# A change to a kernel

A Trainium2 kernel in raw Bass. Each change is traced through the code before it is run; then its result is given, and at the end why.

## The inputs

From the reference program:

~~~python
kernel_name = 'mk_gnn_resnorm_d4_gnn_r32_e9d445'
~~~

The reference program's inputs, by name, type and shape:

~~~text
x: float32 [50000, 128]
src: int32 [25000]
dst: int32 [25000]
edge_attr_64: float32 [25000, 64]
edge_weight: float32 [25000]
L0_gnn_W_fc: float32 [128, 128]
L0_gnn_w_attn: float32 [16]
L0_gnn_bias: float32 [128]
L1_gnn_W_src: float32 [128, 128]
L1_gnn_W_dst: float32 [128, 128]
L1_gnn_attn: float32 [8, 16]
L1_gnn_W_out: float32 [128, 128]
L1_gnn_b_out: float32 [128]
L1_gnn_gamma: float32 [128]
L1_gnn_beta: float32 [128]
L2_gnn_Ws: float32 [3, 128, 128]
L2_gnn_att_src: float32 [3, 128]
L2_gnn_att_dst: float32 [3, 128]
L2_gnn_bias: float32 [3, 128]
L3_gnn_W1: float32 [320, 256]
L3_gnn_b1: float32 [256]
L3_gnn_W2: float32 [256, 128]
L3_gnn_b2: float32 [128]
~~~

## The kernel

This version passes the check below. Parts that the changes do not touch are left out, as marked.

~~~python
import concourse.bass as bass
from concourse import mybir
from contextlib import ExitStack
fp32 = mybir.dt.float32
i32 = mybir.dt.int32
bf16 = mybir.dt.bfloat16
ALU = mybir.AluOpType
ACT = mybir.ActivationFunctionType
AX = mybir.AxisListType
P = 128
N_NODES = 50000
N_EDGES = 25000
D = 128
HEADS = 8
HD = D // HEADS
J = -(-N_EDGES // P)
SLOTS = P * J
ET = 4
EG = J // ET
NT = 8
# ... lines 21 to 23 left out
EXT = D + 2
ROWS = SLOTS + N_NODES
# ... lines 26 to 30 left out
PAIRS = EG // 2
class Chain:
    def __init__(self, eng, sem):
        self.base = sem.base if isinstance(sem, From) else 0
        self.sem = sem.sem if isinstance(sem, From) else sem
        self.eng, self.off, self.n = eng, self.base, 0
    def start(self, g, per, shift=0):
        self.off, self.n, self.per = g * per + (shift + self.base), 0, per
    def finish(self):
        assert self.n == self.per, (self.n, self.per)
    def inc(self, ins):
        self.n += 1
        ins.then_inc(self.sem, 1)
    def sync(self):
        hold(self.eng, self.sem, self.off + self.n)
    def fused(self):
        self.eng.wait_ge(self.sem, self.off + self.n)
    def link(self, ins):
        self.inc(ins)
        self.sync()
class From:
    def __init__(self, sem, base):
        self.sem, self.base = sem, base
def hold(eng, sem, value):
    if isinstance(sem, From):
        sem, value = sem.sem, value + sem.base
    eng.wait_ge(sem, value)
    if not isinstance(value, int):
        eng.nop(nofuse=True)
def load_store(load, store, eng):
    load(0, 0, 0, True)
    load(1, 1, 0, True)
    for g in range(2):
        store(g, g, 0, True)
        load(g + 2, g, 1, False)
    with eng.Fori(1, PAIRS - 1) as t:
        for b in range(2):
            store(t * 2 + b, b, t, False)
            load(t * 2 + b + 2, b, t + 1, False)
    store(EG - 3, 0, PAIRS - 1, False)
    load(EG - 1, 0, PAIRS, False)
    store(EG - 2, 1, PAIRS - 1, False)
    store(EG - 1, 0, PAIRS, False)
def skewed(eng, parts, n=2):
    top = max(lag for _, lag in parts)
    start = -(-(top + n) // n) * n
    assert EG % n == 1
    def one(s):
        for part, lag in parts:
            g = s - lag
            if 0 <= g < EG:
                part(g, g % n, g // n, g < n)
    for s in range(start):
        one(s)
    with eng.Fori(start // n, EG // n) as t:
        for q in range(n):
            for part, lag in parts:
                b = (q - lag) % n
                part(t * n + (q - lag), b, t + (q - lag - b) // n, False)
    for s in range(EG - 1, EG + top):
        one(s)
def groups(eng, body):
    body(0, 0, 0, True)
    body(1, 1, 0, True)
    with eng.Fori(1, PAIRS) as t:
        body(t * 2, 0, t, False)
        body(t * 2 + 1, 1, t, False)
    body(EG - 1, 0, PAIRS, False)
def build(nc, x, src, dst, ew, ea, w0t, w_attn, bias0, w_src, w_dst, attn, w_out, b_out, gamma, beta,
          w2, a_src, a_dst, b2, w31, b31, w32, b32, out):
    ctx = ExitStack()
    with ctx:
# ... lines 103 to 106 left out
        def two(name):
            return [sem(f"{name}{b}") for b in range(2)]
# ... lines 109 to 112 left out
        t1 = dram("t1", (ROWS, D))
        x2s = [dram(f"x2s{m}", (SLOTS, D)) for m in range(3)]
        t2 = [dram(f"t2_{m}", (ROWS, EXT)) for m in range(3)]
        t3 = dram("t3", (ROWS, D))
        acc = dram("acc", (N_NODES + P, D))
# ... lines 118 to 121 left out
        tri = sb("tri", [P, P])
# ... lines 123 to 125 left out
        src_f = sb("src_f", [P, J])
# ... lines 127 to 141 left out
        gsrc = sb("gsrc", [P, J], i32)
        gdst = sb("gdst", [P, J], i32)
# ... lines 144 to 147 left out
        cur = sb("cur", [P, 2, ET], i32)
        cur2 = sb("cur2", [P, 2, ET], i32)
# ... lines 150 to 168 left out
        H = sb("H", [P, J, EXT])
        S = sb("S", [P, HEADS, J])
        F = sb("F", [P, HEADS, J])
        B = sb("B", [P, HEADS, J])
        colv = sb("colv", [P, HEADS])
# ... lines 174 to 181 left out
        bufa = sb("bufa", [P, 2, NT, D])
        bufb = sb("bufb", [P, 2, NT, D])
        bufc = sb("bufc", [P, NT, D])
        bufd = sb("bufd", [P, NT, D])
        bufT = sb("bufT", [P, 2, NT, D])
        trow = sb("trow", [P, 3, NT, EXT])
        gbuf = sb("gbuf", [P, 2, ET, EXT])
        av = bufb[:, 0, 0:6, :].rearrange("p (m t) f -> p m t f", m=3)
        w0a = bufd[:, 2, :]
        eab = trow[:, 0:2, :, :].rearrange("p b r e -> p b (r e)")[:, :, 0:ET * 64].rearrange(
            "p b (j f) -> p b j f", f=64)
        eaT = trow[0:64, 2, :, :].rearrange("p r e -> p (r e)")[:, 0:ET * P]
        srep = bufd[:, ET:2 * ET, :]
        cnt = sb("cnt", [P, ET])
# ... lines 196 to 198 left out
        spare = sb("spare", [P, 1])
# ... lines 200 to 205 left out
        Hflat = H[:, :, :].rearrange("p j e -> p (j e)")
        n_dense = [0]
        def dense_buf(n):
            at = n_dense[0]
            n_dense[0] += n * NT * D
# ... lines 211 to 216 stand in the diff
        def bc(ap, n):
            return ap.unsqueeze(1).broadcast_to([P, n, D])
        def rows4(ap, g):
            return ap[0:SLOTS, :].rearrange("(p j) w -> p j w", p=P)[:, bass.ds(g * ET, ET), :]
        def node_rows(ap, g, off=0, parts=P):
            return ap[bass.ds(off + g * (P * NT), parts * NT), :].rearrange("(p r) w -> p r w", r=NT)
# ... lines 223 to 228 left out
        s_scat = two("s_slots_scattered")
        s_gmap = two("s_rows_looked_up")
        K6, K5 = range(6), range(5)
        s_ga = [two(f"s_gathered{k}_") for k in K6]
        s_idx = sem("s_indices_copied")
        at = [0]
        def idx(n):
            at[0] += n * EG
            return From(s_idx, at[0] - n * EG)
        gi0, s_scq, s_mapq, gi1, gi2, gi3, gi4, s_asq, gi5 = (idx(n) for n in (2, 2, 2, 2, 1, 1, 1, 1, 2))
        s_gi = [gi0, gi1, gi2, gi3, gi4, gi5]
# ... lines 240 to 242 left out
        s_he = [sem(f"s_h_kept{k}") for k in K5]
        s_sv = [sem(f"s_scored{k}") for k in (0, 1)]
        s_xst = two("s_x0dst_stored")
        s_sm = [sem(f"s_softmax{k}") for k in K5]
        s_moved, s_exp, s_scan = sem("s_softmax_moved"), sem("s_softmax_exp"), sem("s_scanned")
        s_smp = [From(s_moved, n) for n in (0, 5, 10, 16, 22)]
        s_sme = [From(s_exp, n) for n in (0, 1, 2, 4, 6)]
        s_b = [From(s_scan, k * SCAN) for k in K5]
        CLD = [16, 16, 32, 32, 48]
        s_slots_in = two("s_slots_loaded")
        s_cl = [[From(s_slots_in[b], (PAIRS + 1 - b) * sum(CLD[:k])) for b in range(2)] for k in K5]
        s_agg = [sem(f"s_aggregated{k}") for k in K5]
        s_y = {k: sem(f"s_slot_y{k}") for k in (1, 4)}
        s_z = sem("s_slot_z")
        s_xo = [sem(f"s_slot_out{k}") for k in K5]
        s_sg = {k: sem(f"s_slot_sigmoid{k}") for k in (2, 3, 4)}
        s_ct = {k: sem(f"s_slot_turned{k}") for k in (1, 2, 3)}
        s_ce = {k: sem(f"s_slot_T_kept{k}") for k in (1, 2, 3)}
        s_cm = {k: sem(f"s_slot_rows{k}") for k in (1, 2, 3)}
        s_cr = {k: sem(f"s_slot_rows_kept{k}") for k in (1, 2, 3)}
# ... lines 263 to 269 stand in the diff
        s_da_ = sem("s_dense_a")
        s_dtt = sem("s_dense_t")
        s_A = [sem(f"s_dense_A{n}") for n in range(5)]
        s_Bm = [sem(f"s_dense_B{m}") for m in range(3)]
# ... lines 274 to 280 left out
        s_dx1 = two("s_x1_stored")
        s_dx3 = two("s_x3_stored")
        s_dt2 = [sem(f"s_t2_stored{m}") for m in range(3)]
        s_el = two("s_edge_attr_loaded")
        s_ma = sem("s_message_act")
        s_mp = sem("s_message_pe")
        s_mv = sem("s_message_dve")
        s_add = sem("s_messages_added")
        s_fl = [sem(f"s_final_loaded{b}") for b in range(4)]
        s_fs = [sem(f"s_final_stored{b}") for b in range(4)]
# ... lines 291 to 298 stand in the diff
        DA1, DA2, DA3, DA4 = 2 * NT, 1 + NT + 2 * NT, NT + 2 + 2 * NT, NT
        DB = [1, 1, 2 + 2 * NT]
        mark = {}
        block = ctx.enter_context(nc.Block())
# ... lines 303 to 305 left out
        def _(dve):
            v = nc.vector
            c = Chain(dve, s_vset)
# ... lines 309 to 313 left out
            c.inc(v.tensor_copy(src_f[:], src_i[:]))
# ... lines 315 to 340 left out
            c.inc(v.tensor_copy(bufc[:, 0, :], kf.broadcast_to([P, P])))
            c.inc(v.tensor_copy(bufc[:, 1, :], kl.broadcast_to([P, P])))
            c.sync()
            mark["rep"] = c.n
# ... lines 345 to 396 left out
            def softmax(k):
# ... lines 398 to 408 left out
                else:
                    dve.wait_ge(s_he[k], EG)
                    dve.wait_ge(s_cr[k - 1], EG * 4)
# ... lines 412 to 463 left out
            def scan_messages(k, cs):
# ... lines 465 to 481 left out
                mark[f"cf{k}"] = c.n
# ... lines 483 to 493 left out
            def slot_update(k):
                def quad(t, b):
                    return t[:, b * ET:(b + 1) * ET, :]
                def aggregate(g, b, r, first):
                    c = Chain(dve, s_agg[k])
                    c.start(g, AGG[k])
                    hold(dve, s_cl[k][b], r * CLD[k] + CLD[k])
                    for i in range(ET):
                        hj = H[:, bass.ds(g * ET + i, 1), 0:D].rearrange("p a f -> p (a f)")
                        c.inc(v.scalar_tensor_tensor(hj, Cf[:, 0:D], firstm[:, bass.ds(g * ET + i, 1)], hj, ALU.mult, ALU.add))
                    c.sync()
                    if k >= 2:
                        for i in range(ET):
                            hj = H[:, bass.ds(g * ET + i, 1), 0:D].rearrange("p a f -> p (a f)")
                            c.inc(v.scalar_tensor_tensor(hj, gbuf[:, b, i, 0:D], es[:, bass.ds(g * ET + i, 1)], hj,
# ... lines 509 to 513 left out
                    hg = H[:, bass.ds(g * ET, ET), 0:D]
                    to = quad(bufc, b)
                    if heads[k] == 1:
                        c.inc(v.tensor_tensor(to, hg, B[:, 0, bass.ds(g * ET, ET)].unsqueeze(2).broadcast_to([P, ET, D]), ALU.mult))
                    else:
                        c.inc(v.tensor_tensor(to.rearrange("p j (h f) -> p j h f", f=HD),
                                              hg.rearrange("p j (h f) -> p j h f", f=HD),
                                              B[:, :, bass.ds(g * ET, ET)].rearrange("p h j -> p j h").unsqueeze(3).broadcast_to([P, ET, HEADS, HD]),
                                              ALU.mult))
                    if k == 0:
                        c.sync()
                        c.link(v.tensor_tensor(to, to, bufa[:, b, 0:ET, :], ALU.add))
                        c.inc(v.tensor_tensor(to, to, bc(bias_bc[:], ET), ALU.add))
                        stats(c, lambda i: bufc[:, b * ET + i, :], ET, 0, b)
# ... lines 528 to 534 stand in the diff
                    c = Chain(dve, s_xo[k])
                    c.start(g, ET)
                    hold(dve, s_rc[0], g * 2 + 2)
                    hold(dve, s_agg[0], g * AGG[0] + AGG[0])
                    stored_before(g, b, r, first)
                    scale(c, lambda i: bufc[:, b * ET + i, :], lambda i: bufb[:, b, i, :], ET, 0, b)
                    c.finish()
                def y1(g, b, r, first):
                    c = Chain(dve, s_y[1])
# ... lines 544 to 547 left out
                    c.inc(v.tensor_tensor(quad(bufd, b), PS[2][:, :].rearrange("p (j f) -> p j f", f=D),
                                          bufa[:, b, 0:ET, :], ALU.add))
                    stats(c, lambda i: bufd[:, b * ET + i, :], ET, 0, b)
                    c.finish()
                def z1(g, b, r, first):
                    c = Chain(dve, s_z)
                    c.start(g, Z1)
                    c.inc(v.tensor_tensor(bufa[:, b, ET:2 * ET, :], bufa[:, b, 0:ET, :], bc(bet_bc[:], ET), ALU.add))
                    hold(dve, s_rc[1], g * 2 + 2)
                    hold(dve, s_y[1], g * (1 + 2 * ET) + 1 + 2 * ET)
                    scale(c, lambda i: bufd[:, b * ET + i, :], lambda i: bufd[:, b * ET + i, :], ET, 0, b)
                    c.sync()
                    c.link(v.tensor_tensor(quad(bufd, b), quad(bufd, b), bc(gam_bc[:], ET), ALU.mult))
                    if not first:
                        hold(dve, s_xo[1], g * ET - ET)
                    c.inc(v.tensor_tensor(bufb[:, b, ET:2 * ET, :], quad(bufd, b), bufa[:, b, ET:2 * ET, :], ALU.add))
                    stats(c, lambda i: bufb[:, b, ET + i, :], ET, 1, b)
                    c.finish()
                def out1(g, b, r, first):
                    c = Chain(dve, s_xo[1])
# ... lines 568 to 573 left out
                    scale(c, lambda i: bufb[:, b, ET + i, :], lambda i: bufb[:, b, i, :], ET, 1, b)
                    c.finish()
                def out2(g, b, r, first):
                    c = Chain(dve, s_xo[k])
# ... lines 578 to 638 left out
            def dense_a3(g, b, r, first):
# ... lines 640 to 645 left out
                c.link(v.tensor_tensor(dy[:, 0], dy[:, 0], bc(gam_bc[:], NT), ALU.mult))
# ... lines 647 to 650 left out
            def dense_a4(g, b, r, first):
                c = Chain(dve, s_A[3])
# ... lines 653 to 660 left out
            def dense_b(m):
                def body(g, b, r, first):
                    c = Chain(dve, s_Bm[m])
# ... lines 664 to 678 left out
            skewed(dve, [(dense_a2, 1), (dense_b(2), 3), (dense_b(0), 2), (dense_a3, 1), (dense_b(1), 2),
                         (dense_a1, 0), (dense_a4, 1)])
            def score1(g, b, r, first):
                c = Chain(dve, s_sv[1])
                c.start(g, 3)
                hold(dve, s_he[1], g * 2 + 2)
                c.link(v.tensor_tensor(bufb[:, b, 0:ET, :], bufb[:, b, 0:ET, :],
                                       PS[6 + b][:, :].rearrange("p (j f) -> p j f", f=D), ALU.max))
                c.link(v.tensor_tensor(bufb[:, b, 0:ET, :], bufb[:, b, 0:ET, :], bc(attn_bc[:], ET), ALU.mult))
                c.inc(v.tensor_reduce(S[:, :, bass.ds(g * ET, ET)].rearrange("p h j -> p j h"),
                                      bufb[:, b, 0:ET, :].rearrange("p j (h f) -> p j h f", f=HD), AX.X, ALU.add))
                c.finish()
            groups(dve, score1)
            scan_messages(1, softmax(1))
            slot_update(1)
# ... lines 694 to 699 stand in the diff
                sj = src_f[:, bass.ds(g * ET, ET)]
# ... lines 701 to 715 stand in the diff
                c.link(v.tensor_tensor(idf[:], idf[:], cnt[:], ALU.mult))
# ... lines 717 to 724 stand in the diff
            def final_stats(g, b, r, first):
                c = Chain(dve, s_fv)
                c.start(g, 2 * NT)
                hold(dve, s_fl[b], r * 16 + 16)
                stats(c, lambda i: fx[:, b, i, :], NT, b, 0)
                c.finish()
            skewed(dve, [(final_stats, 0)], 4)
        @block.scalar
        def _(act):
# ... lines 734 to 739 left out
            def project(k):
                def body(g, b, r, first):
# ... lines 742 to 747 left out
                    move(H[:, bass.ds(g * ET, ET), 0:D], PS[4 + b][:, :].rearrange("p (j f) -> p j f", f=D), s_he[k])
                    if k == 1:
                        if not first:
                            hold(act, s_sv[1], g * 3 - 3)
                        a.activation(bufb[:, b, 0:ET, :], PS[6 + b][:, :].rearrange("p (j f) -> p j f", f=D),
                                     ACT.Copy, scale=0.2).then_inc(s_he[1], 1)
                groups(act, body)
            def exps(k):
                nh = heads[k]
                act.wait_ge(s_sm[k], mark[f"exp{k}"])
# ... lines 758 to 760 left out
            def slot_update(k):
# ... lines 762 to 768 left out
                def sigmoid(g, b, r, first):
# ... lines 770 to 772 left out
                    for i in range(ET):
                        last = a.activation(bufd[:, b * ET + i, :],
                                            H[:, bass.ds(g * ET + i, 1), 0:D].rearrange("p a f -> p (a f)"),
                                            ACT.Sigmoid, scale=B[:, 0, bass.ds(g * ET + i, 1)])
                    last.then_inc(s_sg[k], 1)
                def keep_rows(g, b, r, first):
                    hold(act, s_ct[k], g + 1)
                    if not first:
                        hold(act, s_cm[k], g)
# ... lines 782 to 788 stand in the diff
                    move(trow[:, b, 3:4, :], r4, s_cr[k])
                    move(sdt[:, bass.ds(g * ET, 3), :], r3[:, :, D:EXT], s_cr[k])
                    move(sdt[:, bass.ds(g * ET + 3, 1), :], r4[:, :, D:EXT], s_cr[k])
                skewed(act, {1: [(turn_agg, 0), (keep_rows, 3)],
# ... lines 793 to 795 left out
            def dense_m(m):
                banks = 5 if m == 0 else 2
                def body(g, b, r, first):
                    for q in range(2):
                        hold(act, s_dT[m], g * 2 + q + 1)
                        if q == 0 and not (isinstance(g, int) and g == 0):
                            hold(act, s_dM[m], g * 3)
                        move(dT[:, m, q * ET:(q + 1) * ET, :], PS[q][:, :].rearrange("p (j f) -> p j f", f=P), s_dE[m])
                    if not (isinstance(g, int) and g == 0):
# ... lines 805 to 811 left out
                    for q, w in enumerate((3, 3, 2)):
                        move(trow[:, m, 3 * q:3 * q + w, :],
# ... lines 814 to 820 left out
                    a.activation(dx3[:, b, i, :], dxm[:, b, i, :], ACT.Identity, scale=rs[:, 3, b, i:i + 1],
                                 bias=nmr[:, b, i:i + 1]).then_inc(s_dN, 1)
            project(0)
            exps(0)
# ... lines 825 to 831 stand in the diff
                act.wait_ge(s_dt2[m], EG * 16)
                act.wait_ge(s_Bm[m], EG * DB[m])
                act.wait_ge(s_dM[m], EG * 3)
            project(1)
            exps(1)
            slot_update(1)
            for k in (2, 3, 4):
                act.wait_ge(s_agg[k - 1], EG * AGG[k - 1])
                act.wait_ge(s_xo[k - 1], EG * XO[k - 1])
                def keep(g, b, r, first, k=k):
                    hold(act, s_ga[k][b], r * 64 + 64)
                    move(H[:, bass.ds(g * ET, ET), :], gbuf[:, b, :, :], s_he[k])
# ... lines 844 to 853 stand in the diff
                for q in range(2):
                    move(bufT[:, 0, q * ET:(q + 1) * ET, :], PS[q][:, :].rearrange("p (j f) -> p j f", f=P), s_ma)
                move(eaT, PS[2][0:64, :], s_ma)
                hold(act, s_mp, g * MP + 2)
# ... lines 858 to 860 left out
                hold(act, s_mp, g * MP + 3)
                move(bufd[:, 0:ET, :], PS[6][:, :].rearrange("p (j f) -> p j f", f=D), s_ma)
                hold(act, s_mp, g * MP + 4)
                if not first:
                    hold(act, s_add, g * 64 - 64)
                move(bufb[:, b, 0:ET, :], PS[7][:, :].rearrange("p (j f) -> p j f", f=D), s_ma)
            groups(act, message)
            def final_scale(g, b, r, first):
# ... lines 869 to 871 left out
                for i in range(NT):
                    last = a.activation(fy[:, b, i, :], fx[:, b, i, :], ACT.Identity, scale=rs[:, b, 0, i:i + 1],
                                        bias=nmr[:, b, i:i + 1])
                last.then_inc(s_fv2, 1)
            skewed(act, [(final_scale, 0)], 4)
        @block.tensor
        def _(pe):
            t = nc.tensor
            def mm(to, w, m, start=True, stop=True):
                return t.matmul(to, w, m, start=start, stop=stop)
            pe.wait_ge(s_pset, 9)
            pe.wait_ge(s_vset, mark["rep"])
            t.transpose(PS[0][:, 0:P], bufc[:, 0, :], ident[:])
            t.transpose(PS[0][:, P:2 * P], bufc[:, 1, :], ident[:])
            for n in range(4):
                last = t.transpose(PS[1][0:8, n * P:(n + 1) * P], crep[:, n, :], ident[:])
            last.then_inc(s_eset, 1)
            pe.wait_ge(s_vset, mark["spread_slots"])
            pe.wait_ge(s_pset, 11)
            mm(PS[1][:, 0:1], right[:], dd[:, 0:1]).then_inc(s_eset, 1)
            pe.wait_ge(s_vset, mark["setup"])
            def project(k):
                def body(g, b, r, first):
                    hold(pe, s_ga[k][b], r * 128 + 128)
                    for i in range(ET):
                        t.transpose(PS[b][:, i * P:(i + 1) * P], bufa[:, b, i, :], ident[:])
                    for i in range(ET):
                        last = t.transpose(PS[2 + b][:, i * P:(i + 1) * P], bufa[:, b, ET + i, :], ident[:])
                    last.then_inc(s_tr[k], 1)
# ... lines 901 to 904 left out
                    for i in range(ET):
                        xs, xd = bufT[:, b, i, :], bufT[:, b, ET + i, :]
                        o = PS[4 + b][:, i * D:(i + 1) * D]
                        if k == 0:
# ... lines 909 to 911 left out
                            last = mm(e, xd, w0[:, D:D + HEADS], start=False)
                        else:
# ... lines 914 to 916 left out
                            last = mm(e, xd, wdst[:], start=False)
                    last.then_inc(s_mm[k], 1)
                groups(pe, body)
            def softmax(k):
                nh = heads[k]
                if k >= 2:
                    pe.wait_ge(s_sm[k], mark[f"spread{k}"])
                    mm(PS[1][:, 0:1], right[:], dd[:, 0:1]).then_inc(s_moved, 1)
                for d in "fb":
                    pe.wait_ge(s_sm[k], mark[f"col{d}{k}"])
                    t.transpose(PS[0][0:nh, 0:P], colv[:, 0:nh], ident[:]).then_inc(s_moved, 1)
                    pe.wait_ge(s_sm[k], mark[f"row{d}{k}"])
                    t.transpose(PS[1][:, 0:nh], rowc[0:nh, :], ident[0:nh, 0:nh]).then_inc(s_moved, 1)
                pe.wait_ge(s_sm[k], mark[f"sums{k}"])
                hold(pe, s_b[k], SCAN)
                mm(PS[0][:, 0:D], left[:], H[:, J - 1, 0:D])
                mm(PS[0][:, D:D + nh], left[:], F[:, 0:nh, J - 1]).then_inc(s_moved, 1)
            def ext(m, to, xT, n):
                for i in range(n):
                    o = PS[to + i // 3][:, (i % 3) * EXT:(i % 3 + 1) * EXT]
                    mm(o, xT(i), wext[:, m, :], stop=False)
                    last = mm(o, ones3[:], b3[:, m, :], start=False)
                return last
            def slot_update(k):
                if k in (0, 4):
                    return
                def turn_agg(g, b, r, first):
# ... lines 944 to 946 left out
                    for i in range(ET):
                        last = t.transpose(PS[0][:, i * P:(i + 1) * P], bufc[:, b * ET + i, :], ident[:])
                    last.then_inc(s_wt, 1)
                def times_wout(g, b, r, first):
# ... lines 951 to 953 left out
                    for i in range(ET):
                        o = PS[2][:, i * D:(i + 1) * D]
                        mm(o, bufT[:, 0, i, :], wout[:], stop=False)
                        last = mm(o, ones3[:], b3[:, 3, 0:D], start=False)
                    last.then_inc(s_wm, 1)
                def turn_out(g, b, r, first):
# ... lines 960 to 962 left out
                    for i in range(ET):
                        last = t.transpose(PS[1][:, i * P:(i + 1) * P], bufb[:, b, i, :], ident[:])
                    last.then_inc(s_ct[k], 1)
# ... lines 966 to 974 left out
            def dense_m(m):
                banks = 5 if m == 0 else 2
                def body(g, b, r, first):
                    hold(pe, s_A[3] if m == 0 else s_Bm[m - 1], g * (DA4 if m == 0 else 1) + (DA4 if m == 0 else 1))
                    before = {0: (2, 1), 1: (0, 0), 2: (1, 0)}[m]
                    for q in range(2):
# ... lines 981 to 990 left out
                        for i in range(ET):
                            xi = (dx2 if m == 0 else dxm)[:, b, q * ET + i, :]
                            last = t.transpose(PS[q][:, i * P:(i + 1) * P], xi, ident[:])
                        last.then_inc(s_dT[m], 1)
# ... lines 995 to 1002 left out
                    for i in range(NT):
# ... lines 1004 to 1006 left out
                        mm(o, dT[:, m, i, :], wext[:, m, :], stop=False)
                        last = mm(o, ones3[:], b3[:, m, :], start=False)
                        if i in (2, 5, 7):
                            last.then_inc(s_dM[m], 1)
# ... lines 1011 to 1013 left out
            pe.wait_ge(s_sm[0], mark["cf0"])
            skewed(pe, [(dense_m(2), 1), (dense_m(0), 0), (dense_m(1), 0)])
# ... lines 1016 to 1019 left out
            pe.wait_ge(s_sm[1], mark["cf1"])
            slot_update(1)
            for k in (2, 3, 4):
                pe.wait_ge(s_cr[k - 1], EG * 4)
                softmax(k)
                pe.wait_ge(s_sm[k], mark[f"cf{k}"])
                slot_update(k)
            def message(g, b, r, first):
                hold(pe, s_ga[5][b], r * 128 + 128)
                hold(pe, s_el[b], r * 16 + 16)
                hold(pe, s_mv, g * MV + mark["srep"])
                for i in range(ET):
                    at = slice(i * P, (i + 1) * P)
                    t.transpose(PS[0][:, at], bufa[:, b, i, :], ident[:])
                    t.transpose(PS[1][:, at], bufa[:, b, ET + i, :], ident[:])
                    t.transpose(PS[2][0:64, at], eab[:, b, i, :], ident[:])
                    last = t.transpose(PS[3][:, at], srep[:, i, :], ident[:])
                last.then_inc(s_mp, 1)
                hold(pe, s_ma, g * MA + 3)
                for q in range(2):
                    o = PS[4 + q][:, :]
                    at = slice(q * P, (q + 1) * P)
                    mm(o, w31a[:, at], bufT[:, 0, 0:ET, :].rearrange("p j f -> p (j f)"), stop=False)
                    mm(o, w31b[:, at], bufT[:, 0, ET:2 * ET, :].rearrange("p j f -> p (j f)"), start=False, stop=False)
                    last = mm(o, w31c[:, at], eaT, start=False)
                last.then_inc(s_mp, 1)
                hold(pe, s_ma, g * MA + 5)
                for i in range(ET):
                    o = PS[6][:, i * D:(i + 1) * D]
                    mm(o, bufT[:, 1, i, :], w32s[:, 0, :], stop=False)
                    mm(o, bufT[:, 1, ET + i, :], w32s[:, 1, :], start=False, stop=False)
                    last = mm(o, ones3[:], b3[:, 4, 0:D], start=False)
                last.then_inc(s_mp, 1)
# ... lines 1053 to 1059 stand in the diff
        def _(pool):
            q = nc.gpsimd
            c = Chain(pool, s_pset)
            c.link(q.memset(ident[:], 0.0))
            c.inc(q.affine_select(out=ident[:], in_=ident[:], compare_op=ALU.not_equal, fill=1.0, base=0,
                                  pattern=[[-1, P]], channel_multiplier=1))
            c.link(q.memset(tri[:], 1.0))
            c.inc(q.affine_select(out=tri[:], in_=tri[:], compare_op=ALU.is_gt, fill=0.0, base=0,
# ... lines 1068 to 1074 left out
            pool.wait_ge(s_vset, mark["lr"])
# ... lines 1076 to 1080 left out
            pool.wait_ge(s_vset, mark["setup"])
            def fetch(table, idx, to, cur_, b, sem_):
                for i in range(ET):
                    q.indirect_dma_start(out=to(i), out_offset=None, in_=table,
                                         in_offset=bass.IndirectOffsetOnAxis(ap=cur_[:, b, i:i + 1], axis=0)
                                         ).then_inc(sem_, 16)
            def gather2(k, table, isrc, idst, free):
                def body(g, b, r, first):
                    c = Chain(pool, s_gi[k])
                    c.start(g, 2)
                    if not first:
                        hold(pool, s_ga[k][b], r * 128)
                        free(g, b, r)
                    c.inc(q.tensor_copy(cur[:, b, :], isrc[:, bass.ds(g * ET, ET)]))
                    c.inc(q.tensor_copy(cur2[:, b, :], idst[:, bass.ds(g * ET, ET)]))
                    c.sync()
                    fetch(table, None, lambda i: bufa[:, b, i, :], cur, b, s_ga[k][b])
                    fetch(table, None, lambda i: bufa[:, b, ET + i, :], cur2, b, s_ga[k][b])
                return body
# ... lines 1100 to 1102 left out
            groups(pool, gather2(0, x[:, :], src_i, dstc, free0))
            pool.wait_ge(s_slots, 16)
            for b in range(2):
                pool.wait_ge(s_ga[0][b], (PAIRS + 1 - b) * 128)
            def scatter_slots(g, b, r, first):
# ... lines 1108 to 1114 left out
                for i in range(ET):
                    q.indirect_dma_start(out=slot_of_node[:, :], out_offset=bass.IndirectOffsetOnAxis(ap=cur[:, b, i:i + 1], axis=0),
                                         in_=cur2[:, b, i:i + 1], in_offset=None, bounds_check=N_NODES - 1,
                                         oob_is_err=False).then_inc(s_scat[b], 16)
            groups(pool, scatter_slots)
            for b in range(2):
                pool.wait_ge(s_scat[b], (PAIRS + 1 - b) * 64)
            def look_up(g, b, r, first):
                c = Chain(pool, s_mapq)
                c.start(g, 2, -g if first else -2)
                if not first:
                    hold(pool, s_gmap[b], r * 64)
                    c.inc(q.tensor_copy(gsrc[:, bass.ds(g * ET - 2 * ET, ET)], cur2[:, b, :]))
                c.inc(q.tensor_copy(cur[:, b, :], src_i[:, bass.ds(g * ET, ET)]))
                c.sync()
                fetch(slot_of_node[:, :], None, lambda i: cur2[:, b, i:i + 1], cur, b, s_gmap[b])
            def root(ready, count, out_sem, which, n, with_mean=False):
                per = 4 if with_mean else 2
                def body(g, b, r, first):
                    c = Chain(pool, out_sem)
                    c.start(g, per)
# ... lines 1136 to 1146 left out
            def dense_a(g, b, r, first):
# ... lines 1148 to 1150 left out
                q.tensor_tensor(da[:, b], dx[:, b], bc(bias_bc[:], NT), ALU.add).then_inc(s_da_, 1)
            def dense_t(g, b, r, first):
# ... lines 1153 to 1155 left out
                q.tensor_tensor(dt_[:, b], dx1[:, b], bc(bet_bc[:], NT), ALU.add).then_inc(s_dtt, 1)
            pool.wait_ge(s_agg[0], EG * AGG[0])
            skewed(pool, [(root(s_A[1], DA2, s_rd[1], 1, NT), 2), (root(s_Bm[2], DB[2], s_rd[3], 3, NT, True), 4),
                          (dense_t, 2), (root(s_A[2], DA3, s_rd[2], 2, NT), 2),
                          (root(s_A[0], DA1, s_rd[0], 0, NT), 1), (dense_a, 0), (look_up, 0)])
            for g in (EG - 2, EG - 1):
                b = g % 2
                pool.wait_ge(s_gmap[b], (PAIRS + 1 - b) * 64)
                q.tensor_copy(gsrc[:, g * ET:(g + 1) * ET], cur2[:, b, :]).then_inc(s_idx, 1)
# ... lines 1165 to 1171 stand in the diff
                pool.wait_ge(s_dx3[b], (PAIRS + 1 - b) * 32)
            for m in range(3):
                pool.wait_ge(s_dt2[m], EG * 16)
            groups(pool, gather2(1, t1[:, :], gsrc, gdst, lambda g, b, r: hold(pool, s_tr[1], g - 1)))
            for b in range(2):
                pool.wait_ge(s_ga[1][b], (PAIRS + 1 - b) * 128)
            skewed(pool, [(root(s_y[1], 1 + 2 * ET, s_rc[1], 0, ET), 0), (root(s_z, Z1, s_rc2, 1, ET), 0)])
            for k in (2, 3, 4):
                stored(k - 1)
                def gather1(g, b, r, first, k=k):
                    c = Chain(pool, s_gi[k])
                    c.start(g, 1)
                    if not first:
                        hold(pool, s_ga[k][b], r * 64)
                        hold(pool, s_he[k], g - 1)
                    c.link(q.tensor_copy(cur[:, b, :], gsrc[:, bass.ds(g * ET, ET)]))
                    fetch(t2[k - 2][:, :], None, lambda i: gbuf[:, b, i, :], cur, b, s_ga[k][b])
                groups(pool, gather1)
                for b in range(2):
                    pool.wait_ge(s_ga[k][b], (PAIRS + 1 - b) * 64)
# ... lines 1192 to 1194 left out
            def scatter_acc(g, b, r, first):
                c = Chain(pool, s_asq)
# ... lines 1197 to 1199 left out
                c.link(q.tensor_copy(cur[:, b, :], dscat[:, bass.ds(g * ET, ET)]))
                hold(pool, s_xo[4], g * ET + ET)
                for i in range(ET):
                    q.indirect_dma_start(out=acc[:, :], out_offset=bass.IndirectOffsetOnAxis(ap=cur[:, b, i:i + 1], axis=0),
                                         in_=bufb[:, b, i, :], in_offset=None, bounds_check=N_NODES - 1,
                                         oob_is_err=False).then_inc(s_asc[b], 16)
            skewed(pool, [(root(s_y[4], 2 + 2 * ET, s_rc[4], 0, ET), 0), (scatter_acc, 1)])
            for b in range(2):
                pool.wait_ge(s_asc[b], (PAIRS + 1 - b) * 64)
            stored(4)
# ... lines 1210 to 1220 stand in the diff
        def _(sp):
            n_loads = [0]
            def load(to, of, slow=False):
                n_loads[0] += 1
                sp.dma_start(to, of, allow_slow_non_contiguous=slow).then_inc(s_ld, 16)
            load(src_i[:], src)
            load(dst_i[:], dst)
            load(lew[:], ew)
            load(w0[:, 0:D], w0t)
            load(wa_bc[:], w_attn.unsqueeze(0).broadcast_to([P, HD]))
            load(bias_bc[:], bias0.unsqueeze(0).broadcast_to([P, D]))
            load(wsrc[:], w_src)
            load(wdst[:], w_dst)
            load(attn_bc[:], attn.unsqueeze(0).broadcast_to([P, D]))
            load(wout[:], w_out)
            load(bo_bc[:], b_out.unsqueeze(0).broadcast_to([P, D]))
            load(gam_bc[:], gamma.unsqueeze(0).broadcast_to([P, D]))
            load(bet_bc[:], beta.unsqueeze(0).broadcast_to([P, D]))
            load(wext[:, :, 0:D], w2.rearrange("m k n -> k m n"))
            load(av[:, :, 0, :], a_src.unsqueeze(0).broadcast_to([P, 3, D]))
            load(av[:, :, 1, :], a_dst.unsqueeze(0).broadcast_to([P, 3, D]))
            load(w31a[:], w31[0:D, :])
            load(w31b[:], w31[D:2 * D, :])
            load(w31c[:], w31[2 * D:2 * D + 64, :])
            load(b31c[:], b31)
            load(w32s[:], w32.rearrange("(t p) n -> p t n", p=P))
            sp.wait_ge(s_pset, 9)
            load(brow[:, 0:3, 0:D], b2.unsqueeze(0).broadcast_to([3, 3, D]))
            load(brow[:, 3, 0:D], b_out.unsqueeze(0).broadcast_to([3, D]))
            load(brow[:, 4, 0:D], b32.unsqueeze(0).broadcast_to([3, D]))
            load(kfn[0:P - 1, 0:1], dst[1:P, 0:1], slow=True)
            load(kfn[1:P, 1:2], dst[0:P - 1, J - 1:J], slow=True)
            assert n_loads[0] == N_LOADS
            sp.dma_start(slot_of_node.rearrange("(p c) w -> p (c w)", p=P), node_i[:]).then_inc(s_slots, 16)
            sp.dma_start(acc[N_NODES:N_NODES + P, :], ident[:]).then_inc(s_accp, 16)
            def keep_dst(g, b, r, first):
                hold(sp, s_ga[0][b], r * 128 + 128)
                sp.dma_start(rows4(x0_dst, g), bufa[:, b, ET:2 * ET, :]).then_inc(s_xst[b], 16)
# ... lines 1259 to 1265 stand in the diff
                        hold(sp, *[(s_agg[0], (g - 1) * AGG[0]), (s_z, (g - 1) * Z1), (s_xo[2], g - 1), (s_xo[3], g - 1),
                                   (s_y[4], (g - 1) * (2 + 2 * ET))][k])
                    def get(to, of):
                        sp.dma_start(to, rows4(of, g)).then_inc(s_slots_in[b], 16)
                    get(bufa[:, b, 0:ET, :], [x0_dst, t1, x2s[0], x2s[1], x2s[2]][k])
                    if k >= 2:
                        get(gbuf[:, b, :, :], t2[k - 2])
                    if k == 4:
# ... lines 1274 to 1288 stand in the diff
                if not first:
                    hold(sp, s_da_, g - 1)
                sp.dma_start(dx[0:parts, b, :, :], node_rows(x, g, 0, parts)).then_inc(s_dl[b], 16)
            def parts_of(g):
                return TAIL if isinstance(g, int) and g == EG - 1 else P
            def store_x1(g, b, r, first):
                n = parts_of(g)
                hold(sp, s_A[1], g * DA2 + DA2)
                sp.dma_start(node_rows(t1, g, SLOTS, n), dx1[0:n, b, :, :]).then_inc(s_dx1[b], 16)
            def store_rows(m):
                def body(g, b, r, first):
                    n = parts_of(g)
                    hold(sp, s_dR[m], g * 3 + 3)
                    sp.dma_start(node_rows(t2[m], g, SLOTS, n), trow[0:n, m, :, :]).then_inc(s_dt2[m], 16)
                return body
            def store_x3(g, b, r, first):
                n = parts_of(g)
                hold(sp, s_dN, g * NT + NT)
                sp.dma_start(node_rows(t3, g, SLOTS, n), dx3[0:n, b, :, :]).then_inc(s_dx3[b], 16)
                sp.dma_start(node_rows(acc, g, 0, n), dx3[0:n, b, :, :]).then_inc(s_dx3[b], 16)
            skewed(sp, [(dense_load, 0), (store_x1, 2), (store_rows(2), 4), (store_rows(0), 3), (store_x3, 4),
                        (store_rows(1), 3)])
# ... lines 1311 to 1317 stand in the diff
            def edge_attr(g, b, r, first):
                if not first:
                    hold(sp, s_mp, g * MP - 2 * MP + 1)
                sp.dma_start(eab[:, b, :, :], rows4(ea, g)).then_inc(s_el[b], 16)
            groups(sp, edge_attr)
            sp.wait_ge(s_add, EG * 64)
            sp.wait_ge(s_mp, EG * MP)
# ... lines 1325 to 1333 left out
            skewed(sp, [(final_load, 0), (final_store, 2)], 4)
            for b in range(4):
                sp.wait_ge(s_fs[b], (EG // 4 + (b == 0)) * 16)
            all_of(s_el, 16)
# ... lines 1338 to 1380 left out
~~~

## The check

Each version is built for the chip and then run in the instruction-level simulator with its race detector on. The run must end, and the outputs must be finite and agree with the reference within bounds. A version can fail by a data race, a semaphore race, a deadlock, NaN or inf, wrong values, a read of memory that it has not written, or a refusal by the build. The simulator fills memory that was never written with NaN and refuses most reads of bytes that still belong to an earlier tile.

## Change 1, to the kernel above

~~~diff
--- before.py
+++ after.py
@@ -211,6 +211,11 @@
             return Hflat[:, at:at + n * NT * D].rearrange("p (b r f) -> p b r f", b=n, f=D)
         fx, fy = (Hflat[:, n * 4 * NT * D:(n + 1) * 4 * NT * D].rearrange("p (b r f) -> p b r f", b=4, f=D)
                   for n in range(2))
+        at3 = 2 * 4 * NT * D
+        same = Hflat[:, at3:at3 + 2 * ET * ET * P].rearrange("p (b i q) -> p b i q", b=2, i=ET)
+        at3 += 2 * ET * ET * P
+        before = Hflat[:, at3:at3 + ET * P]
+        lower = Hflat[:, at3 + ET * P:at3 + (ET + ET * (ET + 1) // 2) * P]
         dx, da, dx1, dy, dt_, dx2, dxm, dx3 = (dense_buf(n) for n in (2, 2, 2, 1, 2, 2, 2, 2))
         dsig, dT = dense_buf(3), dense_buf(3)
         PS = [ctx.enter_context(nc.psum_tensor(f"ps{i}", [P, 512], fp32)) for i in range(8)]
@@ -263,7 +268,9 @@
         s_wt, s_we, s_wm = sem("s_agg_turned"), sem("s_agg_T_kept"), sem("s_wout_product")
         s_rc = {k: sem(f"s_slot_rstd{k}") for k in (0, 1, 4)}
         s_rc2 = sem("s_slot_rstd_second")
-        s_cs = [two(f"s_slots_stored{k}_") for k in K5]
+        s_slots_out, s_rows_out = two("s_slots_stored"), two("s_rows_stored")
+        s_cs = [[From(s_slots_out[b], (PAIRS + 1 - b) * 16 * k) for b in range(2)] for k in K5]
+        s_ts = {k: [From(s_rows_out[b], (PAIRS + 1 - b) * 16 * (k - 1)) for b in range(2)] for k in (1, 2, 3)}
         s_asc = two("s_acc_rows_scattered")
         s_accp = sem("s_acc_padding")
         s_dl = two("s_nodes_loaded")
@@ -291,8 +298,7 @@
         s_fv = sem("s_final_dve")
         s_fv2 = sem("s_final_out")
         s_fr = sem("s_final_rstd")
-        CST = [16, 32, 32, 32, 16]
-        MA, MP, MV = 7, 4, 13
+        MA, MP, MV = 7, 4, 3 * ET + 6
         AGG = [4 + 1 + 2 + 2 * ET, ET + 1, 2 * ET, 2 * ET, 2 * ET]
         XO = [ET, ET, 1, 1, ET]
         Z1 = 1 + ET + 2 + 2 * ET
@@ -528,7 +534,7 @@
                     c.finish()
                 def stored_before(g, b, r, first):
                     if not first:
-                        hold(dve, s_cs[k][b], r * CST[k])
+                        hold(dve, s_cs[k][b], r * 16)
                         if k == 4:
                             hold(dve, s_asc[b], r * 64)
                 def out0(g, b, r, first):
@@ -694,6 +700,9 @@
             for k in (2, 3, 4):
                 scan_messages(k, softmax(k))
                 slot_update(k)
+            c.inc(v.memset(before[:, 0:(ET - 1) * P], 1.0))
+            c.inc(v.tensor_copy(before[:, (ET - 1) * P:ET * P], tri[:]))
+            c.sync()
             def dedup(g, b, r, first):
                 c = Chain(dve, s_mv)
                 c.start(g, MV)
@@ -701,15 +710,21 @@
                 c.inc(v.tensor_copy(srep, sj.unsqueeze(2).broadcast_to([P, ET, P])))
                 mark["srep"] = c.n
                 hold(dve, s_mp, g * MP + 1)
-                if not (isinstance(g, int) and g == 0):
-                    hold(dve, s_mp, g * MP)
+                if not first:
+                    hold(dve, s_mp, (g - 1) * MP)
                 for i in range(ET):
-                    c.inc(v.tensor_scalar(bufc[:, i, :], PS[3][:, i * P:(i + 1) * P], src_f[:, bass.ds(g * ET + i, 1)],
+                    c.inc(v.tensor_scalar(same[:, b, i, :], PS[3][:, :], src_f[:, bass.ds(g * ET + i, 1)],
                                           None, ALU.is_equal))
                 mark["same"] = c.n
                 c.sync()
-                c.link(v.tensor_tensor(bufc[:, ET:2 * ET, :], bufc[:, 0:ET, :], bc(tri[:], ET), ALU.mult))
-                c.link(v.tensor_reduce(cnt[:], bufc[:, ET:2 * ET, :], AX.X, ALU.add))
+                low = [(slice(i * (i + 1) // 2 * P, (i + 1) * (i + 2) // 2 * P)) for i in range(ET)]
+                for i in range(ET):
+                    c.inc(v.tensor_tensor(lower[:, low[i]], same[:, b, i, 0:(i + 1) * P],
+                                          before[:, (ET - 1 - i) * P:ET * P], ALU.mult))
+                c.sync()
+                for i in range(ET):
+                    c.inc(v.tensor_reduce(cnt[:, i:i + 1], lower[:, low[i]], AX.X, ALU.add))
+                c.sync()
                 c.link(v.tensor_scalar(cnt[:], cnt[:], 0.0, None, ALU.is_equal))
                 c.link(v.tensor_tensor(cnt[:], cnt[:], real[:, bass.ds(g * ET, ET)], ALU.mult))
                 c.link(v.tensor_scalar(idf[:], sj, spare[:, 0:1], None, ALU.subtract))
@@ -717,8 +732,6 @@
                 if not first:
                     hold(dve, s_add, g * 64 - 64)
                 c.link(v.tensor_scalar(idx_add[:, b, :], idf[:], spare[:, 0:1], None, ALU.add))
-                mark["idx"] = c.n
-                c.link(v.tensor_scalar(colv[:, 0:1], spare[:, 0:1], 1.0, None, ALU.mult))
                 c.finish()
             groups(dve, dedup)
             dve.wait_ge(s_mv, EG * MV)
@@ -782,7 +795,7 @@
                     move(bufT[:, 1, 0:ET, :], PS[1][:, :].rearrange("p (j f) -> p j f", f=P), s_ce[k])
                     hold(act, s_cm[k], g + 1)
                     if not first:
-                        hold(act, s_cs[k][b], r * CST[k])
+                        hold(act, s_ts[k][b], r * 16)
                     r3 = PS[3][:, 0:3 * EXT].rearrange("p (j e) -> p j e", e=EXT)
                     r4 = PS[4][:, 0:EXT].rearrange("p (j e) -> p j e", e=EXT)
                     move(trow[:, b, 0:3, :], r3, s_cr[k])
@@ -825,7 +838,7 @@
             act.wait_ge(s_agg[0], EG * AGG[0])
             skewed(act, [(dense_m(2), 3), (dense_m(0), 2), (dense_scale, 3), (dense_m(1), 2)])
             for q in range(2):
-                act.wait_ge(s_cs[0][q], (PAIRS + 1 - q) * CST[0])
+                hold(act, s_cs[0][q], (PAIRS + 1 - q) * 16)
                 act.wait_ge(s_dx1[q], (PAIRS + 1 - q) * 16)
                 act.wait_ge(s_dx3[q], (PAIRS + 1 - q) * 32)
             for m in range(3):
@@ -844,10 +857,10 @@
                 groups(act, keep)
                 exps(k)
                 for q in range(2):
-                    act.wait_ge(s_cs[k - 1][q], (PAIRS + 1 - q) * CST[k - 1])
+                    hold(act, s_ts[k - 1][q], (PAIRS + 1 - q) * 16)
                 slot_update(k)
             for q in range(2):
-                act.wait_ge(s_cs[4][q], (PAIRS + 1 - q) * CST[4])
+                hold(act, s_cs[4][q], (PAIRS + 1 - q) * 16)
                 act.wait_ge(s_asc[q], (PAIRS + 1 - q) * 64)
             def message(g, b, r, first):
                 hold(act, s_mp, g * MP + 1)
@@ -1053,7 +1066,9 @@
                 hold(pe, s_ma, g * MA + 6)
                 hold(pe, s_mv, g * MV + mark["same"])
                 for i in range(ET):
-                    last = mm(PS[7][:, i * D:(i + 1) * D], bufc[:, i, :], bufd[:, i, :])
+                    for n in range(ET):
+                        last = mm(PS[7][:, i * D:(i + 1) * D], same[:, b, n, i * P:(i + 1) * P], bufd[:, n, :],
+                                  start=n == 0, stop=n == ET - 1)
                 last.then_inc(s_mp, 1)
             groups(pe, message)
         @block.gpsimd
@@ -1165,7 +1180,9 @@
             hold(pool, s_mapq, 2 * EG)
             def stored(k):
                 for b in range(2):
-                    pool.wait_ge(s_cs[k][b], (PAIRS + 1 - b) * CST[k])
+                    hold(pool, s_cs[k][b], (PAIRS + 1 - b) * 16)
+                    if k in s_ts:
+                        hold(pool, s_ts[k][b], (PAIRS + 1 - b) * 16)
             stored(0)
             for b in range(2):
                 pool.wait_ge(s_dx1[b], (PAIRS + 1 - b) * 16)
@@ -1210,11 +1227,12 @@
             g2 = gather2(5, t3[:, :], gsrc, gdst, lambda g, b, r: hold(pool, s_mp, g * MP - 2 * MP + 1))
             def add(g, b, r, first):
                 hold(pool, s_ma, g * MA + MA)
-                hold(pool, s_mv, g * MV + mark["idx"])
+                hold(pool, s_mv, g * MV + MV)
+                if not (isinstance(g, int) and g == 0):
+                    hold(pool, s_add, g * 64)
                 for i in range(ET):
                     q.indirect_dma_start(out=acc[:, :], out_offset=bass.IndirectOffsetOnAxis(ap=idx_add[:, b, i:i + 1], axis=0),
                                          in_=bufb[:, b, i, :], in_offset=None, compute_op=ALU.add).then_inc(s_add, 16)
-                    hold(pool, s_add, g * 64 + i * 16 + 16)
             load_store(g2, add, pool)
             skewed(pool, [(root(s_fv, 2 * NT, s_fr, None, NT, True), 0)], 4)
         @block.sync
@@ -1259,7 +1277,7 @@
             groups(sp, keep_dst)
             def all_of(pair, per):
                 for b in range(2):
-                    sp.wait_ge(pair[b], (PAIRS + 1 - b) * per)
+                    hold(sp, pair[b], (PAIRS + 1 - b) * per)
             def slots(k):
                 def load_(g, b, r, first):
                     if not first:
@@ -1274,15 +1292,20 @@
                         get(bufa[:, b, ET:2 * ET, :], x2s[0])
                 def store(g, b, r, first):
                     hold(sp, s_xo[k], g * XO[k] + XO[k])
-                    sp.dma_start(rows4([t1, x2s[0], x2s[1], x2s[2], t3][k], g), bufb[:, b, 0:ET, :]).then_inc(s_cs[k][b], 16)
-                    if k in (1, 2, 3):
-                        hold(sp, s_cr[k], g * 4 + 4)
-                        sp.dma_start(rows4(t2[k - 1], g), trow[:, b, 0:ET, :]).then_inc(s_cs[k][b], 16)
-                skewed(sp, [(load_, 0), (store, [2, 4, 3, 3, 3][k])])
+                    sp.dma_start(rows4([t1, x2s[0], x2s[1], x2s[2], t3][k], g), bufb[:, b, 0:ET, :]).then_inc(
+                        s_slots_out[b], 16)
+                def store_rows(g, b, r, first):
+                    hold(sp, s_cr[k], g * 4 + 4)
+                    sp.dma_start(rows4(t2[k - 1], g), trow[:, b, 0:ET, :]).then_inc(s_rows_out[b], 16)
+                skewed(sp, {0: [(load_, 0), (store, 2)],
+                            1: [(load_, 0), (store, 3), (store_rows, 4)],
+                            2: [(load_, 0), (store, 2), (store_rows, 3)],
+                            3: [(load_, 0), (store, 2), (store_rows, 3)],
+                            4: [(load_, 0), (store, 3)]}[k])
             sp.wait_ge(s_tr[0], EG)
             all_of(s_xst, 16)
             slots(0)
-            all_of(s_cs[0], CST[0])
+            all_of(s_cs[0], 16)
             sp.wait_ge(s_agg[0], EG * AGG[0])
             def dense_load(g, b, r, first):
                 parts = TAIL if isinstance(g, int) and g == EG - 1 else P
@@ -1311,7 +1334,8 @@
             sp.wait_ge(s_tr[1], EG)
             slots(1)
             for k in (2, 3, 4):
-                all_of(s_cs[k - 1], CST[k - 1])
+                all_of(s_cs[k - 1], 16)
+                all_of(s_ts[k - 1], 16)
                 sp.wait_ge(s_xo[k - 1], EG * XO[k - 1])
                 sp.wait_ge(s_he[k], EG)
                 slots(k)
~~~

### Trace

1. Inventory, in diff order.
 - New H aliases: `same` [2,4,512], `before` [512], `lower` [1280].
 - `s_cs` becomes bases on `s_slots_out`; `s_ts` is new, on `s_rows_out`.
 - `CST` goes; `MV` becomes `3 * ET + 6`.
 - `stored_before` waits `r * 16`.
 - DVE fills `before`; `dedup` compares all four columns; `mark["idx"]` and the `colv` write go.
 - `keep_rows` waits `s_ts`; ACT end waits are rewritten.
 - PE bank 7: four accumulating matmuls per column.
 - Pool: `stored` holds both pairs; `add` waits once per group.
 - SP: row stores become their own part with new lags; `all_of` uses `hold`.

2. Do the aliases fit? J = 196, EXT = 130, so Hflat has 25480 elements. `fx, fy` take 0..8191. `same` takes 8192..12287, `before` 12288..12799 and `lower` 12800..14079. They are mutually disjoint, clear of `fx`/`fy`, and nothing new is allocated. The dense buffers there belong to a finished phase, since H has been rewritten by `keep` for k = 2..4.

3. Who else touches H when `v.memset(before[:, 0:(ET - 1) * P], 1.0)` runs? DVE has issued all of `slot_update(4)`. The other reader is ACT's `sigmoid`, which signals `s_sg[4]`; the DVE wait on it lies in left-out lines. The sigmoid feeds the k = 4 output, so a wait before its use is expected. PE's H read is column 195, at 25350 and above, outside the aliases. The fill's `c` is the outer chain as far as printed, `Chain(dve, s_vset)`. Extra increments there only exceed earlier thresholds. `c.sync()` orders the fill before its readers.

4. Count in `dedup`: srep 1, compares 4, products 4, reductions 4, then is_equal, real, subtract, mult, add = 5. The total is 18 and `3 * ET + 6` = 18, so `c.finish()` holds. `mark["same"]` = 5. No printed line uses `mark["idx"]` any more; `add` waits `g * MV + MV`.

5. Semantics. PE transposes `srep[:, i, :]`, so PS[3][p, n*128+q] = src(q,n). `same[b,i][p, n*128+q]` is src(p,i) == src(q,n). `before[:, (ET-1-i)*P:ET*P]` is i blocks of ones, then `tri`: for i = 0 only tri, for i = 3 384 ones and tri. This marks equal slots in earlier columns, or earlier partitions of the same column. `low` gives 0:128, 128:384, 384:768, 768:1280, with lengths equal to (i+1)*128. Every reduction writes one column of `cnt`. All operands are 2-D fp32, and PS[3] is the only PSUM input.

6. The matmul for column i sums over n: `same[:, b, n, i*P:(i+1)*P]`[q,p] = (src(q,n) == src(p,i)), times `bufd[:, n, :]`[q]. That is the total of all equal-source messages in the group, matching one surviving index per source. Does `start=n == 0` spoil bank 7? The Trainium skill's PSUM page says a starting matmul clears the written bits of the whole bank but not the data. Each column's group is complete before the next begins, so no open sum is cut.

7. Reuse of `same[:, b]`. At g = 2 DVE has waited `s_mp >= 9`, so PE's group 0 (value 4) and group 1 (8) are complete. At g = 24 it is 97 and at g = 48 193. This is stronger than the added `(g - 1) * MP`. `lower` and `cnt` are DVE-only, with syncs between users. PS[3] for g+1 needs `s_mv` (g+1)*18+1, after the compares of g. `bufd[:, 0:ET]` is rewritten only after `s_mp` reaches (g+1)*4+3, past bank 7 of g.

8. `add`. Group g waits `s_add >= g*64`: 64 at g = 1, 3072 at g = 48. Groups do not overlap and only full totals are waited for. Can two of the four DMAs in one group touch the same node row? `cnt` keeps only the first equal slot, so live indices are unique. Losers and padding go to `spare[p]`, which is the same for all four columns. Partition p with two losers therefore gives two unordered accumulates into one row. The rows are apparently the padding of `acc`, seeded by SP with `ident`, and they are not node results. The Trainium skill's DMA page warns that an accumulate beside another access of the same bytes can lose an addition. Here the lost value goes nowhere. Whether the detector resolves indirect rows is not printed. `scatter_acc` issues four unordered indirect writes over `acc[:, :]`, but with padding perhaps out of bounds, so that does not settle this case. It stays open.

9. Padding: could a padded slot's src equal a real one and now suppress it across columns? `real` zeroes only the padded slot's own index, after the comparison. The padding's src values are left out, so this is a small value risk.

10. Semaphore bases. EG = 49, PAIRS = 24: 25 stores on b = 0, 24 on b = 1. `s_cs[k][0]` base is 400k, `s_cs[k][1]` 384k; `s_ts` uses k-1. `hold` adds the base. The next k's stores start after `all_of` on both pairs, so counts do not mix. A later store of the same b is issued only after the output that waited for the earlier one.

11. Which waits did the row-store half of `CST` provide? `stored_before` once implied row store g-2, hence PE's `turn_out(g-2)` read of `bufb[:, b]`. Now only the slot store is implied. For k = 1, `out1(g)` follows `y1(g)`, which reads PE's PS[2] product. For k = 2, 3 it follows `sigmoid(g)`, and ACT's earlier `keep_rows` waits `s_cm`. PE's part order (966 to 974) and the opening waits of `out1`/`out2` are left out, so the ordering is not proved. This is the riskiest removed wait. `trow[:, b]` itself is closed by `hold(act, s_ts[k][b], r * 16)`.

12. Crossing phases: may `bufb` be overwritten at k+1 by a `first` output? Pool's `stored(k-1)` holds both pairs before gathering, ACT `keep` needs the gather, and DVE needs `s_he[k]` at EG. This closes it. ACT's wait on `s_ts[k-1]` alone suffices for `trow`; after k = 4 it holds `s_cs[4]` and `s_asc` before writing `bufb`.

13. New SP lags. At k = 1, step s issues load(s), store(s-3), rows(s-4); ACT's `keep_rows` lag is 3, so rows(s-4) needs ACT step s-1. At k = 2, 3 store(s-2) needs the DVE output lag to be at most 2; the list is left out, but k = 0 uses the same distance. `skewed` with top 4 starts its loop at step 6, where the smallest g is 2, not first. Step 48 and the tail stop at g = 48.

14. Weighing: shapes, counts, index algebra and bank reuse close. What remains is the dump-row overlap inside one `add` group, the `bufb` read by `turn_out`, and unseen lags, none shown to fail. The riskiest new access is the cross-column accumulate; its node rows are closed by `before` with `cnt`, and its groups by `hold(pool, s_add, g * 64)`. The forecast is a pass, with a data race as the main alternative.

Verdict before the run: it passes the check (chance of passing: 70 in 100).

### Result

The version failed with a data race.

~~~text
RaceCondition: Single-core race (core 0)
READ(acc) without proper synchronization with prior op WRITE(acc) that updates s_messages_added to 1744, but this READ only waited on s_messages_added >= 1728. Both are SDMA packets (numbered per (queue, engine) ring, over the whole run, in the order their producers registered them): prior is packet #2300 on SWDGE queue 0 (qPoolDynamic) engine 15; current is packet #2301 on SWDGE queue 0 (qPoolDynamic) engine 15: same ring (engine 15), but no packet from #2300 up to (not including) #2301 carries DMB, and a bit on the later packet itself orders nothing before it. Remedy: DMB on the earlier pack [cut]
Prior Instruction I-10858 :  PL DMACopy out=[dt.float32@acc_set:[[128, 50128], [1, 128]]] in=[dt.float32@bufb_set+1024:[[2048, 128], [1, 128]], dt.int32@idx_add_set+4:[[8, 128], [1, 1]], R[Pool_last_index_10856]] queue=qPoolDynamic mode=Copy oob_is_err=True cce_op=AluOpType.add single_packet=False ant_dge_precooked=False  update:S[s_messages_added]+=16
Current Instruction I-10861 :  PL DMACopy out=[dt.float32@acc_set:[[128, 50128], [1, 128]]] in=[dt.float32@bufb_set+1152:[[2048, 128], [1, 128]], dt.int32@idx_add_set+5:[[8, 128], [1, 1]], R[Pool_last_index_10859]] queue=qPoolDynamic mode=Copy oob_is_err=True cce_op=AluOpType.add single_packet=False ant_dge_precooked=False  update:S[s_messages_added]+=16
~~~

## Trying a fix

Step 8 left this open. The 1728 is g * 64 at g = 27; 1744 is column 0's accumulate, unordered before column 1's. Padding starts at slot 25000, partition 127, column 108, so both likely hit one `spare` row. Each column needs its own seeded rows.

~~~diff
--- before.py
+++ after.py
@@ -115,5 +115,5 @@
         t2 = [dram(f"t2_{m}", (ROWS, EXT)) for m in range(3)]
         t3 = dram("t3", (ROWS, D))
-        acc = dram("acc", (N_NODES + P, D))
+        acc = dram("acc", (N_NODES + ET * P, D))
         ident = sb("ident", [P, P])
         ones3 = sb("ones3", [3, P], bf16)
@@ -217,4 +217,6 @@
         before = Hflat[:, at3:at3 + ET * P]
         lower = Hflat[:, at3 + ET * P:at3 + (ET + ET * (ET + 1) // 2) * P]
+        at3 += (ET + ET * (ET + 1) // 2) * P
+        spare_rows = Hflat[:, at3:at3 + ET]
         dx, da, dx1, dy, dt_, dx2, dxm, dx3 = (dense_buf(n) for n in (2, 2, 2, 1, 2, 2, 2, 2))
         dsig, dT = dense_buf(3), dense_buf(3)
@@ -703,4 +705,6 @@
             c.inc(v.memset(before[:, 0:(ET - 1) * P], 1.0))
             c.inc(v.tensor_copy(before[:, (ET - 1) * P:ET * P], tri[:]))
+            for i in range(ET):
+                c.inc(v.tensor_scalar(spare_rows[:, i:i + 1], spare[:, 0:1], float(i * P), None, ALU.add))
             c.sync()
             def dedup(g, b, r, first):
@@ -728,9 +732,9 @@
                 c.link(v.tensor_scalar(cnt[:], cnt[:], 0.0, None, ALU.is_equal))
                 c.link(v.tensor_tensor(cnt[:], cnt[:], real[:, bass.ds(g * ET, ET)], ALU.mult))
-                c.link(v.tensor_scalar(idf[:], sj, spare[:, 0:1], None, ALU.subtract))
+                c.link(v.tensor_tensor(idf[:], sj, spare_rows, ALU.subtract))
                 c.link(v.tensor_tensor(idf[:], idf[:], cnt[:], ALU.mult))
                 if not first:
                     hold(dve, s_add, g * 64 - 64)
-                c.link(v.tensor_scalar(idx_add[:, b, :], idf[:], spare[:, 0:1], None, ALU.add))
+                c.link(v.tensor_tensor(idx_add[:, b, :], idf[:], spare_rows, ALU.add))
                 c.finish()
             groups(dve, dedup)
@@ -1271,5 +1275,6 @@
             assert n_loads[0] == N_LOADS
             sp.dma_start(slot_of_node.rearrange("(p c) w -> p (c w)", p=P), node_i[:]).then_inc(s_slots, 16)
-            sp.dma_start(acc[N_NODES:N_NODES + P, :], ident[:]).then_inc(s_accp, 16)
+            sp.dma_start(acc[N_NODES:N_NODES + ET * P, :].rearrange("(p i) w -> p i w", i=ET),
+                         bc(ident[:], ET)).then_inc(s_accp, 16)
             def keep_dst(g, b, r, first):
                 hold(sp, s_ga[0][b], r * 128 + 128)
~~~

Column i now discards into its own block of 128 rows, so the four accumulates of a group share neither a discard row nor a node row, and `g * 64` orders the groups. `MV` stays 18, `spare_rows` ends at 14084 of 25480, and one DMA still brings `s_accp` 16. The risks are the unseen values of `spare`, the repeated `ident` source, and padding sources that might suppress a real slot in a later column. Chance of passing: 80 in 100.

The patched version passed the check.

The run bears out that separating the columns' discard rows suffices, with one wait per group kept. This cures the fault; it gives up no overlap and costs 3 * 128 more `acc` rows. "Padding starts at slot 25000" guesses at left-out lines: the printed counts show only 88 slots beyond the edges. The report at g = 27, whose columns are 108 to 111, fits the guess but does not name the row. The block of 128 rows likewise rests on unseen `spare`. No printed line shows another place to mend; the patched version was not run on a chip.

## Why change 1 failed

The deciding rule is the DMA page's in the Trainium skill: an accumulate reads its destination and writes it later, and nothing holds the bytes in between. Within one ring, a later packet's read is not ordered after an earlier packet's write, so for these Pool DMAs a wait for the full count or an explicit drain on Pool has to supply that order. Before the change, `hold(pool, s_add, g * 64 + i * 16 + 16)` followed every accumulate and protected live and discard rows alike.

On a chip the page says that an addition can be lost. If only spare rows collide, node sums survive. The definition of `spare` is left out, so harm is unclear.

The trace in hindsight. Step 8 reached the right pair of accesses, then set it aside with "Here the lost value goes nowhere". That answers whether values go wrong, while the check also fails a bare data race. Step 14 then counted the overlap among things "none shown to fail".

The printed code was enough to rate it higher. Step 8 named the padding but worked only with losers. `real` zeroes `cnt` for a padded slot, so that slot takes the spare row too; if the padding stands at the end, the collision needs no loser at all. Whether the detector resolves rows did not matter much: resolved rows still coincide, and unresolved ones overlap entirely. The patched version still issues four accumulates into `acc` with no wait between them and passes, so the detector does resolve rows.

The counts in steps 2, 4, 7 and 10 recount correctly. The waits questioned in step 11 and the lags of step 13 stand unchanged in the patched version, so no fault is shown there. The patched version also keeps the cross-column comparison of step 9 and agrees with the reference, so on this input the padding brought no value out of bounds.

To carry over. When waits between accumulating indirect DMAs are removed because indices were made unique, check the discarded entries too: a shared dump row is still an unordered read and write of the same bytes, which the race detector reports even if no result uses it.
